# A change to a kernel

A Trainium2 kernel in Tile for eight cores. Each change is traced through the code before it is run; then its result is given, and at the end why.

## The inputs

From the reference program:

~~~python
kernel_name = 'mk_hybrid_d1_jaxref_r8_ef69be'
~~~

The reference program's inputs, by name, type and shape, before any split over the cores:

~~~text
L0_attn_a_hidden_states: bfloat16 [2, 1024, 256]
L0_attn_a_Wq: bfloat16 [256, 256]
L0_attn_a_bq: bfloat16 [256]
L0_attn_a_Wk: bfloat16 [256, 256]
L0_attn_a_bk: bfloat16 [256]
L0_attn_a_Wv: bfloat16 [256, 256]
L0_attn_a_bv: bfloat16 [256]
L0_attn_a_Wo: bfloat16 [256, 256]
L0_attn_a_bo: bfloat16 [256]
L0_attn_b_wq: bfloat16 [256, 256]
L0_attn_b_wk: bfloat16 [256, 64]
L0_attn_b_wv: bfloat16 [256, 64]
L0_attn_b_wo: bfloat16 [256, 256]
L0_ffn_w_gate: bfloat16 [256, 1024]
L0_ffn_w_up: bfloat16 [256, 1024]
L0_ffn_w_down: bfloat16 [1024, 256]
~~~

## The kernel

This version passes the check below.

~~~python
from contextlib import ExitStack, nullcontext
import ml_dtypes
import numpy as np
from concourse import bass, mybir
from concourse.libnrt import (
    PhysicalAddress,
    get_dma_mask_from_physical,
    logical_to_physical_core_id,
)
F32 = mybir.dt.float32
BF16 = mybir.dt.bfloat16
F16 = mybir.dt.float16
I32 = mybir.dt.int32
AF = mybir.ActivationFunctionType
OP = mybir.AluOpType
ENG = mybir.EngineType
P = 128
D = 256
H = 32
HD = 8
EPS = 1e-5
SCALE = 1.0 / float(np.sqrt(8.0))
GROUPS = [list(range(8))]
KVW = 208
def input_shard_spec():
    return {}
def _peer(arm, rank):
    base = arm.logical - arm.logical % 8
    me = int(arm) % 128
    ph = logical_to_physical_core_id(base + rank, arm.node_id_4, trn_type="TRN2") % 128
    return PhysicalAddress.from_phys(ph), get_dma_mask_from_physical(me, ph)
def _split_engines(masks):
    n = 16 // len(masks)
    taken, out = 0, []
    for m in masks:
        free = [e for e in range(16) if (m & ~taken) >> e & 1][:n]
        assert len(free) == n
        s = sum(1 << e for e in free)
        taken |= s
        out.append(s)
    return out, n
def kernel(tc, ins, outs):
    nc = tc.nc
    V, A, G, T, S = nc.vector, nc.scalar, nc.gpsimd, nc.tensor, nc.sync
    x_in = ins["L0_attn_a_hidden_states"]
    out = outs[0]
    bf = ml_dtypes.bfloat16
    j = np.arange(P)[:, None]
    i = np.arange(P)[None, :]
    eye = np.eye(P, dtype=np.float32)
    negd0 = np.where(j < i, -1e10, 0.0).astype(np.float32)
    keep0 = (j >= i).astype(np.float32)
    keep1 = (j < i).astype(np.float32)
    c_tab = nc.inline_tensor(np.concatenate([eye, negd0, keep0, keep1], axis=1).astype(bf), name="ctab")
    c_eyeh = nc.inline_tensor(eye.astype(np.float16), name="eyeh")
    keepw = np.stack([keep1 if (k % 4) > 0 else np.ones_like(keep1) for k in range(8)]).astype(bf)
    c_keepw = nc.inline_tensor(keepw, name="keepw")
    blk = (np.arange(P)[:, None] // HD == np.arange(16)[None, :]).astype(bf)
    c_blk = nc.inline_tensor(blk, name="blk")
    winm = np.zeros((P, 15, P), np.float32)
    winm[:, 7, :] = np.where(i < j, -1e10, 0.0)
    winm[:, 6, :] = np.where(i >= j, -1e10, 0.0)
    c_win = nc.inline_tensor(winm.reshape(P, 15 * P).astype(bf), name="winm")
    jrow = np.tile(np.repeat(3 - np.arange(4), 64), 2).reshape(1, 512)
    c_j = nc.inline_tensor(np.ascontiguousarray(np.broadcast_to(jrow, (P, 512)).astype(np.int32)), name="jtab")
    with ExitStack() as es:
        cp = es.enter_context(tc.sbuf_pool(name="const", bufs=1))
        wp = es.enter_context(tc.sbuf_pool(name="work", bufs=2))
        pp = es.enter_context(tc.sbuf_pool(name="probs", bufs=4))
        ps_s = es.enter_context(tc.psum_pool(name="ps_s", bufs=2))
        ps_m = es.enter_context(tc.psum_pool(name="ps_m", bufs=2))
        ps_pv = es.enter_context(tc.psum_pool(name="ps_pv", bufs=2))
        pid = S.partition_id()
        xt = cp.tile([P, 8, D], BF16, name="xt")
        xrows = x_in[:, :, :].flatten().rearrange("(r f) -> r f", f=D)
        batch_row = (pid // 4) * 1024
        def load_x(s):
            base = ((pid + s) % 4) * 256 + batch_row
            S.dma_start(
                out=xt[:, 2 * s : 2 * s + 2, :],
                in_=xrows[bass.ds(base, 256), :].rearrange("(t p) f -> p t f", p=P),
            )
        def load_w(eng, name, cols):
            t = cp.tile([P, 2, cols], BF16, name="w_" + name)
            eng.dma_start(out=t[:], in_=ins[name].rearrange("(k p) c -> p k c", p=P))
            return t
        def load_col(eng, name):
            t = cp.tile([P, 2], BF16, name="c_" + name)
            with nc.allow_non_contiguous_dma(reason="bias columns"):
                eng.dma_start(out=t[:], in_=ins[name].rearrange("(k p) -> p k", p=P))
            return t
        def load_row(eng, name):
            t = cp.tile([P, D], BF16, name="r_" + name)
            eng.dma_start(out=t[:], in_=ins[name][:].partition_broadcast(P))
            return t
        blkm = cp.tile([P, 16], BF16, name="blkm")
        A.dma_start(out=blkm[:], in_=c_blk[:, :])
        wq = load_w(A, "L0_attn_a_Wq", D)
        load_x(0)
        identh_t = cp.tile([P, P], F16, name="identh")
        S.dma_start(out=identh_t[:], in_=c_eyeh[:, :])
        identh = identh_t[:]
        wk = load_w(S, "L0_attn_a_Wk", D)
        bqc = load_col(S, "L0_attn_a_bq")
        bkc = load_col(S, "L0_attn_a_bk")
        wv = load_w(S, "L0_attn_a_Wv", D)
        bvb = load_row(S, "L0_attn_a_bv")
        load_x(1)
        load_x(2)
        load_x(3)
        xh = cp.tile([64, 4, D], BF16, name="xh")
        S.dma_start(out=xh[:], in_=xrows[bass.ds(pid * 256, 256), :].rearrange("(a p) f -> p a f", p=64))
        bob = load_row(S, "L0_attn_a_bo")
        wg = load_w(S, "L0_ffn_w_gate", 1024)
        wu = load_w(S, "L0_ffn_w_up", 1024)
        wd = cp.tile([P, 2, 4, D], BF16, name="wd")
        S.dma_start(out=wd[:], in_=ins["L0_ffn_w_down"].rearrange("(g p j) c -> p g j c", g=2, p=P))
        jt = cp.tile([P, 512], I32, name="jt")
        S.dma_start(out=jt[:], in_=c_j[:, :])
        wqb0 = load_w(S, "L0_attn_b_wq", D)
        wkb0 = load_w(S, "L0_attn_b_wk", 64)
        wvb = load_w(S, "L0_attn_b_wv", 64)
        ct = cp.tile([P, 4, P], BF16, name="ct")
        S.dma_start(out=ct[:], in_=c_tab[:, :].rearrange("p (a f) -> p a f", a=4))
        ident, nd0, kp0, kp1 = (ct[:, a, :] for a in range(4))
        kpw_t = cp.tile([P, P], BF16, name="kpw_t")
        S.dma_start(out=kpw_t[:], in_=c_keepw[bass.ds(pid, 1), :, :].rearrange("o p f -> (o p) f"))
        woh = cp.tile([P, 2, D], BF16, name="woh")
        wobh = cp.tile([P, 2, D], BF16, name="wobh")
        woa_v = ins["L0_attn_a_Wo"].rearrange("(k i d) n -> i k d n", i=2, d=8)
        wob_v = ins["L0_attn_b_wo"].rearrange("(v c i d) n -> c i v d n", v=8, c=2, i=2)
        for i2 in range(2):
            for c2 in range(2):
                S.dma_start(out=woh[c2 * 64 : c2 * 64 + 64, i2, :], in_=woa_v[i2, c2 * 8 : c2 * 8 + 8])
                S.dma_start(out=wobh[c2 * 64 : c2 * 64 + 64, i2, :], in_=wob_v[c2, i2])
        mhalf = cp.tile([P, 1], F32, name="mhalf")
        G.memset(mhalf[:], -0.5)
        epst = cp.tile([P, 1], F32, name="epst")
        V.memset(epst[:], EPS)
        warm = cp.tile([P, 1], F32, name="warm")
        A.activation(warm[:], epst[:], AF.Sqrt)
        msk = cp.tile([P, 16, 64], BF16, name="msk")
        V.tensor_copy(msk[:], blkm[:].unsqueeze(2).to_broadcast([P, 16, 64]))
        def evac_T(src, n=P, dst=None, tag="xnT"):
            pst = ps_m.tile([P, 2, P], F16, name="ps_t", tag="m")
            for c in range(2):
                T.transpose(pst[:, c, :], src[:, c * P : (c + 1) * P], identh)
            if dst is None:
                dst = wp.tile([P, 2, n], F16, name="xT", tag=tag + str(n))[:]
            V.tensor_copy(dst, pst[:, :, 0:n])
            return dst
        xn_pad = [cp.tile([P, D], F16, name="xn_pad%d" % k) for k in range(3)]
        cT_pad = [cp.tile([P, 192], BF16, name="cT_pad%d" % k) for k in range(2)]
        hb_pad = [cp.tile([P, 9 * 64], BF16, name="hb_pad%d" % k) for k in range(2)]
        turn = {"xn": 0, "cT": 0, "hb": 0}
        def padded(kind, tiles):
            turn[kind] += 1
            return tiles[turn[kind] % len(tiles)]
        newest_xn = [None]
        def stats(xa, n):
            st = wp.tile([n, 6], F32, name="st", tag="st")
            V.bn_stats(st[:], xa)
            mv = wp.tile([n, 2], F32, name="mv", tag="mv")
            V.bn_aggr(mv[:], st[:])
            return mv
        def rstd_pool(mv, n):
            ve = wp.tile([n, 1], F32, name="ve", tag="ve")
            V.tensor_scalar(ve[:], mv[:, 1:2], EPS, None, OP.add)
            r = wp.tile([n, 1], F32, name="r", tag="r")
            G.tensor_tensor(r[:], ve[:], mhalf[0:n, :], OP.pow)
            return r
        def rstd_act(mv, n):
            sd = wp.tile([n, 1], F32, name="sd", tag="sd")
            A.activation(sd[:], mv[:, 1:2], AF.Sqrt, bias=epst[0:n])
            r = wp.tile([n, 1], F32, name="ra", tag="ra")
            V.reciprocal(r[:], sd[:])
            return r
        def normed(xa, mv, r, n):
            xn = wp.tile([P, D], F16, name="xn", tag="xn") if n == P else padded("xn", xn_pad)
            newest_xn[0] = V.tensor_scalar(xn[0:n], xa, mv[:, 0:1], r[:], OP.subtract, OP.mult)
            return xn[:]
        KT = [cp.tile([P, 8, P], BF16, name="KT%d" % c) for c in range(2)]
        VA = cp.tile([P, 8, H, 9], BF16, name="VA")
        QB = [[cp.tile([P, 16, P], BF16, name="QB%d%d" % (h, c)) for c in range(2)] for h in range(2)]
        xbo = cp.tile([64, 4, D], F32, name="xbo")
        def expand_q(dst, q, tok):
            V.tensor_tensor(dst[:, :, tok], q[:, tok].unsqueeze(1).to_broadcast([P, 16, 64]), msk[:], OP.mult)
        HALF = (slice(0, 64), slice(64, P))
        def proj_q(t, xnT, c, eng):
            psq = ps_m.tile([P, P], F32, name="psq", tag="m")
            for kt in range(2):
                T.matmul(psq[:], wq[:, kt, c * P : (c + 1) * P], xnT[:, kt, :], start=kt == 0, stop=kt == 1)
            qs = wp.tile([P, P], BF16, name="qs", tag="qs")
            if eng is A:
                A.activation(qs[:], psq[:], AF.Identity, bias=bqf[:, c : c + 1])
            else:
                V.tensor_scalar(qs[:], psq[:], bqf[:, c : c + 1], None, OP.add)
            return qs
        def proj_k(t, xnT, cs):
            psk = ps_m.tile([P, 2, P], F32, name="psk", tag="m")
            for c in cs:
                for kt in range(2):
                    T.matmul(psk[:, c, :], wk[:, kt, c * P : (c + 1) * P], xnT[:, kt, :],
                             start=kt == 0, stop=kt == 1)
                V.tensor_scalar(KT[c][:, t, :], psk[:, c, :], bkf[:, c : c + 1], None, OP.add)
        def proj_v(t, xnT):
            psv = ps_m.tile([P, D], F32, name="psv", tag="m")
            for kt in range(2):
                T.matmul(psv[:], xnT[:, kt, :], wv[:, kt, :], start=kt == 0, stop=kt == 1)
            V.tensor_tensor(VA[:, t, :, 0:8], psv[:].rearrange("p (h d) -> p h d", d=8),
                            bvb[:].rearrange("p (h d) -> p h d", d=8), OP.add)
        bqf = cp.tile([P, 2], F32, name="bqf")
        bkf = cp.tile([P, 2], F32, name="bkf")
        newest = [None]
        def scores(u):
            sp = ps_s.tile([P, 1024], F32, name="sp", tag="s")
            neg = u["neg"]
            for b in range(2):
                q = u["q"](b)
                dst = sp[:, b * 512 : b * 512 + 512]
                if len(q.shape) == 3:
                    qdst = dst.rearrange("p (h t) -> p h t", h=q.shape[1])
                else:
                    qdst = dst.rearrange("p (v h t) -> p v h t", v=q.shape[1], h=q.shape[2])
                newest[0] = T.matmul(qdst, u["kt"], q, start=True, stop=neg is None)
                if neg is not None:
                    T.matmul(dst.rearrange("p (h t) -> p h t", t=64), ident,
                             neg.unsqueeze(1).to_broadcast([P, 8, 64]), start=False, stop=True)
            u["pr"] = pp.tile([P, 1024], BF16, name="pr", tag="p")
            A.activation(u["pr"][:], sp[:], AF.Exp, scale=SCALE)
            if u["keep"] is not None:
                pr3 = u["pr"][:].rearrange("p (h t) -> p h t", t=64)
                V.tensor_tensor(pr3, pr3, u["keep"].unsqueeze(1).to_broadcast([P, 16, 64]), OP.mult)
        def weigh(u):
            for k in range(8):
                T.matmul(u["out"](k), u["pr"][:, k * P : (k + 1) * P], u["v"](k),
                         start=u["first"] and k == 0, stop=u["last"], skip_group_check=True)
        def keep_warm(n):
            wps = ps_s.tile([P, 512], F32, name="warm_ps", tag="s")
            with tc.issue_after(newest[0].ins):
                for _ in range(n):
                    newest[0] = T.matmul(wps[:], ident, QB[0][0][:, 0:4, :].rearrange("p h t -> p (h t)"),
                                         start=True, stop=True)
        pending = []
        chains = []
        def advance():
            room = 420
            for ch in list(chains):
                if ch not in chains:
                    continue
                ch["wait"] -= 1
                if ch["wait"] <= 0 and (ch["cost"] <= room or ch["urgent"]):
                    room -= ch["cost"]
                    with tc.issue_after(newest[0].ins):
                        step = next(ch["gen"], None)
                    if step is None:
                        chains.remove(ch)
                    else:
                        ch["wait"], ch["cost"] = step
        def finish(*names):
            while any(not names or ch["name"] in names for ch in chains):
                for ch in chains[::-1]:
                    if ch in chains and next(ch["gen"], None) is None:
                        chains.remove(ch)
        lock = [None]
        def hold(me):
            while lock[0] is not None and lock[0] is not me:
                yield 1, 0
            lock[0] = me
        def push(u, lag=2):
            if u is not None:
                scores(u)
                pending.append(u)
            while len(pending) > (lag if u is not None else 0):
                w = pending.pop(0)
                weigh(w)
                if w["after"] is not None:
                    name, gen, urgent = w["after"]()
                    chains.append(dict(name=name, gen=gen(urgent), urgent=urgent, cost=0, wait=0))
            if u is not None:
                advance()
            else:
                last = chains.pop()
                finish(("b", 0), ("b", 1))
                with tc.high_priority():
                    for _ in range(3):
                        next(last["gen"])
                    with tc.issue_after(newest[0].ins), tc.issue_after(newest_xn[0].ins):
                        finish()
                    keep_warm(2)
                    for _ in last["gen"]:
                        pass
        rl_all = cp.tile([P, 8, 16], F32, name="rl_all")
        def attn_out(n, parts, w, xres):
            rl = rl_all[:, n, :]
            cx = wp.tile([P, 16, 8], BF16, name="cxh", tag="cxh")
            for sl, pv in parts:
                V.reciprocal(rl[sl, :], pv[:, :, 8])
            for sl, pv in parts:
                V.tensor_tensor(cx[sl], pv[:, :, 0:8], rl[sl, :].unsqueeze(2).to_broadcast([pv.shape[0], 16, 8]), OP.mult)
            yield 2, 70
            pst = ps_m.tile([P, P], BF16, name="ps_c", tag="m")
            T.transpose(pst[:], cx[:].rearrange("p h d -> p (h d)"), ident)
            cT = padded("cT", cT_pad)
            V.tensor_copy(cT[:, 0:P], pst[:])
            yield 1, 260
            pso = ps_m.tile([P, D], F32, name="pso", tag="m")
            for i2 in range(2):
                newest[0] = T.matmul(pso[:], cT[:, i2 * 64 : i2 * 64 + P], w[:, i2, :], start=i2 == 0, stop=i2 == 1)
            x1 = wp.tile([64, D], F32, name="x1", tag="x1", bufs=4)
            V.tensor_tensor(x1[:], pso[0:64], xres, OP.add)
            return x1
        def ln_T(x1, dst=None, final=False):
            mv = stats(x1, 64)
            r = rstd_act(mv, 64) if final else rstd_pool(mv, 64)
            xn = normed(x1, mv, r, 64)
            yield 4, 130
            return evac_T(xn, 64, dst)
        wg4 = wg[:].rearrange("p k (g q j) -> p k g j q", g=2, j=4)
        wu4 = wu[:].rearrange("p k (g q j) -> p k g j q", g=2, j=4)
        def ffn(x1, dst, final=False, urgent=False):
            hT = yield from ln_T(x1, final=final)
            yield from hold(hT)
            pg = ps_m.tile([P, 2, 4, 64], F32, name="pg", tag="m")
            pu = ps_m.tile([P, 2, 4, 64], F32, name="pu", tag="m")
            fl = lambda t: t[:].rearrange("p g j q -> p (g j q)")
            new = lambda name, dt=F32: wp.tile([P, 2, 4, 64], dt, name=name, tag=name)
            ga = new("ga")
            for dst_ps, w4 in ((pg, wg4), (pu, wu4)):
                for g in range(2):
                    if not urgent or (dst_ps is pg and g == 0):
                        yield 1, 260
                    for jj in range(4):
                        for kt in range(2):
                            mm = T.matmul(dst_ps[:, g, jj, :], w4[:, kt, g, jj, :], hT[:, kt, :],
                                          start=kt == 0, stop=kt == 1)
                if dst_ps is pg:
                    if final:
                        A.activation(fl(ga), fl(pg), AF.Silu)
                    else:
                        th = new("th")
                        A.activation(fl(th), fl(pg), AF.Tanh, scale=0.5)
                        V.scalar_tensor_tensor(fl(ga), fl(th), 1.0, fl(pg), OP.add, OP.mult)
            lock[0] = None
            if final:
                newest[0] = mm
                keep_warm(19)
            hh = new("hh")
            V.tensor_tensor(fl(hh), fl(ga), fl(pu), OP.mult)
            ke = new("ke", I32)
            V.scalar_tensor_tensor(fl(ke), fl(hh).bitcast(I32), 0x7FFFFFFC, jt[:], OP.bitwise_and, OP.bitwise_or)
            kf = ke[:].bitcast(F32)
            mx = wp.tile([P, 2, 2, 64], F32, name="mx", tag="mx")
            V.tensor_tensor(mx[:], kf[:, :, 0:2, :], kf[:, :, 2:4, :], OP.max)
            mn = wp.tile([P, 2, 2, 64], F32, name="mn", tag="mn")
            V.tensor_tensor(mn[:], kf[:, :, 0:2, :], kf[:, :, 2:4, :], OP.min)
            lo = wp.tile([P, 3, 2, 64], F32, name="lo", tag="lo")
            V.tensor_tensor(lo[:, 0], mx[:, :, 0, :], mx[:, :, 1, :], OP.min)
            V.tensor_tensor(lo[:, 1], mn[:, :, 0, :], mn[:, :, 1, :], OP.max)
            V.tensor_tensor(lo[:, 2], lo[:, 0], lo[:, 1], OP.max)
            mk = new("mk")
            V.tensor_tensor(mk[:], kf, lo[:, 2].unsqueeze(2).to_broadcast([P, 2, 4, 64]), OP.is_ge)
            hb = padded("hb", hb_pad)
            V.tensor_tensor(hb[:, 0:512], fl(hh), fl(mk), OP.mult)
            yield 99 if urgent == "late" else 6, 0
            yield from hold(hT)
            pd = ps_m.tile([P, D], F32, name="pd", tag="m")
            for m in range(8):
                if m % 2 == 0 and m > 0 and not urgent:
                    yield 1, 260
                mm = T.matmul(pd[:], hb[:, m * 64 : m * 64 + P], wd[:, m // 4, m % 4, :], start=m == 0, stop=m == 7)
            lock[0] = None
            if urgent == "late":
                newest[0] = mm
            if final:
                V.tensor_tensor(dst, pd[0:64], x1, OP.add)
            else:
                V.scalar_tensor_tensor(dst, pd[0:64], 0.5, x1, OP.mult, OP.add)
        mv0 = stats(xt[:, 0, :], P)
        r0 = rstd_act(mv0, P)
        xT0 = evac_T(normed(xt[:, 0, :], mv0, r0, P), P)
        mv1 = stats(xt[:, 1, :], P)
        r1 = rstd_act(mv1, P)
        V.tensor_copy(bqf[:], bqc[:])
        V.tensor_copy(bkf[:], bkc[:])
        for c in range(2):
            qs0 = proj_q(0, xT0, c, A)
            proj_k(0, xT0, (c,))
            expand_q(QB[0][c], qs0, HALF[0])
            expand_q(QB[0][c], qs0, HALF[1])
        V.memset(VA[:, 0, :, 8:9], 1.0)
        proj_v(0, xT0)
        V.memset(VA[:, 1:8, :, 8:9], 1.0)
        tile_T = {}
        def prep(t):
            mv, r = (mv1, r1) if t == 1 else (None, None)
            if mv is None:
                mv = stats(xt[:, t, :], P)
                r = rstd_pool(mv, P)
            xT = evac_T(normed(xt[:, t, :], mv, r, P), P, tag="xnT1" if t == 1 else "xnT")
            tile_T[t] = xT
            proj_k(t, xT, (0, 1))
            proj_v(t, xT)
        prep(1)
        wqb = cp.tile([P, 2, 2, P], BF16, name="wqb")
        wkb = cp.tile([P, 2, P], BF16, name="wkb")
        kv_own = [cp.tile([P, KVW], BF16, name="kv_own%d" % h) for h in range(2)]
        kv_in = [cp.tile([P, 3, KVW], BF16, name="kv_in%d" % h) for h in range(2)]
        x2 = cp.tile([64, 4, D], F32, name="x2")
        XT2 = [cp.tile([P, 2, P], F16, name="XT2_%d" % h) for h in range(2)]
        QB2 = [[cp.tile([P, 16, P], BF16, name="QC%d%d" % (h, c)) for c in range(2)] for h in range(2)]
        gath = [cp.tile([64, 8, D + (2 if k == 3 else 0)], BF16, name="gath%d" % k) for k in range(4)]
        def prep_rest():
            for k in range(4):
                G.tensor_tensor(xbo[:, k, :], xh[:, k, :], bob[0:64, :], OP.add)
            for kt in range(2):
                for t in range(2):
                    G.tensor_copy(
                        wqb[:, kt, t, :].rearrange("p (i v d) -> p i v d", i=2, d=8),
                        wqb0[:, kt, :].rearrange("p (v t i d) -> p t i v d", t=2, i=2, d=8)[:, t],
                    )
            for u in range(2):
                G.tensor_copy(wkb[:, :, u * 64 : u * 64 + 64], wkb0[:])
            for h in range(2):
                G.memset(kv_own[h][:], 1.0)
            for k in range(3):
                G.memset(xn_pad[k][64:P, :], 0.0)
            for k in range(2):
                G.memset(cT_pad[k][:, P:], 0.0)
                G.memset(hb_pad[k][:, 512:], 0.0)
            for gt in gath:
                G.memset(gt[:], 0.0)
        def exchange_kv(h):
            with tc.collective(replica_groups=GROUPS, shared_outs=[kv_in[h][:]], sems=1, alternate_barrier_sems=True) as cc:
                for arm in tc.SwitchCoreId([ENG.Pool], n=128):
                    me = arm.logical % 8
                    b, r = me // 4, me % 4
                    peers = [(s, _peer(arm, b * 4 + (r - s) % 4)) for s in (1, 2, 3)]
                    masks, n = _split_engines([m for _, (_, m) in peers])
                    cc.remote_dma_fused([
                        bass.RemoteDMATransfer(
                            dma_engine_mask=mk, srcs=[kv_own[h][:]],
                            dsts=[bass.Dst(kv_in[h][:, s - 1, :], rid=pa.rid, pnc=pa.pnc, write_sem=cc.sems[0].sem)],
                            alu_op=bass.HOSTGEN_ALU_COPY,
                        )
                        for (s, (pa, _)), mk in zip(peers, masks)
                    ])
                cc.wait_inc(cc.sems[0], 3 * n, acquire=[kv_in[h][:]])
        def send_out(h, src):
            with tc.collective(replica_groups=GROUPS, shared_outs=[gath[h][:]], sems=1, alternate_barrier_sems=True) as cc:
                for arm in tc.SwitchCoreId([ENG.Pool], n=128):
                    me = arm.logical % 8
                    pa, mask = _peer(arm, 0)
                    cc.remote_dma_fused([
                        bass.RemoteDMATransfer(
                            dma_engine_mask=mask, srcs=[src],
                            dsts=[bass.Dst(gath[h][:, me, :], rid=pa.rid, pnc=pa.pnc, write_sem=cc.sems[0].sem)],
                            alu_op=bass.HOSTGEN_ALU_COPY,
                        )
                    ])
                    if me == 0:
                        base = arm.logical - me
                        n = 0
                        for rr in range(8):
                            phs = logical_to_physical_core_id(base + rr, arm.node_id_4, trn_type="TRN2") % 128
                            n += bin(get_dma_mask_from_physical(phs, int(arm) % 128)).count("1")
                        cc.wait_inc(cc.sems[0], n, acquire=[gath[h][:]])
            ov = out[:, :, :].flatten().rearrange("(k p f) -> p k f", k=8, p=256)
            S.dma_start(out=ov[h * 64 : h * 64 + 64], in_=gath[h][:, :, 0:D])
        def kv_b(h):
            xT = XT2[h]
            ps = ps_m.tile([P, 512], F32, name="pskv", tag="m")
            for kt in range(2):
                T.matmul(ps[:, 0:P], wkb[:, kt, :], xT[:, kt, :], start=kt == 0, stop=kt == 1)
            for kt in range(2):
                T.matmul(ps[:, P : P + 64], xT[:, kt, :], wvb[:, kt, :], start=kt == 0, stop=kt == 1)
            V.tensor_copy(kv_own[h][:, 0:P], ps[:, 0:P])
            V.tensor_copy(kv_own[h][:, P : P + 72].rearrange("p (v e) -> p v e", e=9)[:, :, 0:8],
                          ps[:, P : P + 64].rearrange("p (v d) -> p v d", d=8))
            exchange_kv(h)
        def q_b(k):
            h, tok = k // 2, HALF[k % 2]
            psq = ps_m.tile([P, 2, 64], F32, name="psq2", tag="m")
            for c in range(2):
                for kt in range(2):
                    T.matmul(psq[:, c, :], wqb[:, kt, c, :], XT2[h][:, kt, tok], start=kt == 0, stop=kt == 1)
            qs = wp.tile([P, 2, 64], BF16, name="qs2", tag="qs2")
            V.tensor_copy(qs[:], psq[:])
            for c in range(2):
                V.tensor_tensor(QB2[h][c][:, :, tok], qs[:, c, :].unsqueeze(1).to_broadcast([P, 16, 64]), msk[:], OP.mult)
        def units_a(k, t, pv):
            h, tok = k // 2, HALF[k % 2]
            for c in range(2):
                yield dict(
                    q=lambda b, c=c: QB[h][c][:, b * 8 : b * 8 + 8, tok],
                    kt=KT[c][:, t, :],
                    v=lambda j, c=c: VA[:, t, c * 16 + 2 * j : c * 16 + 2 * j + 2, :].rearrange("p h e -> p (h e)"),
                    out=lambda j, c=c: pv[:, c * 8 + j, :],
                    first=t == 0 and c == 0, last=t == 7, neg=None, keep=None,
                    after=(lambda: (("a", k), lambda urgent: after_a(k, pv, urgent), k == 3)) if t == 7 and c == 1 else None,
                )
        def after_a(k, pv, urgent):
            h, tok = k // 2, HALF[k % 2]
            x1 = yield from attn_out(k, [(HALF[0], pv[0:64, :, 0:9]), (HALF[1], pv[64:P, :, 9:18])], woh, xbo[:, k, :])
            yield from ffn(x1[:], x2[:, k, :], urgent=urgent)
            yield from ln_T(x2[:, k, :], XT2[h][:, :, tok])
            if k % 2 == 1:
                yield 1, 200
                finish(("a", k - 1))
                kv_b(h)
            yield 1, 130
            q_b(k)
        def new_pv():
            return ps_pv.tile([P, 16, 18], F32, name="pv", tag="pv")
        pva = [new_pv(), new_pv()]
        for t in range(4):
            prep(t + 2)
            for k in range(2):
                for u in units_a(k, t, pva[k]):
                    push(u)
        prep(6)
        prep(7)
        prep_rest()
        for k in range(2):
            if k == 1:
                for c in range(2):
                    qs1 = proj_q(1, tile_T[1], c, V)
                    expand_q(QB[1][c], qs1, HALF[0])
                    expand_q(QB[1][c], qs1, HALF[1])
            for t in range(4, 8):
                for u in units_a(k, t, pva[k]):
                    push(u)
        for k in range(2, 4):
            pv = new_pv()
            for t in range(8):
                for u in units_a(k, t, pv):
                    push(u)
        pvb = [ps_pv.tile([P, 2, 16, 9], F32, name="pvb%d" % h, tag="pv") for h in range(2)]
        def units_b(k, kh, slot, first, last):
            h, tok = k // 2, HALF[k % 2]
            src = kv_own[kh][:] if slot == 0 else kv_in[kh][:, slot - 1, :]
            va = src[:, P : P + 72].rearrange("p (v e) -> p v e", e=9)
            keep = None
            if slot == 0 and kh <= h:
                keep = (kp0 if kh == h else kp1)[:, tok]
            elif slot == 3 and h == 0 and kh == 1:
                keep = kpw_t[:, tok]
            neg = None
            if k == 0 and kh == 0 and slot == 0:
                neg, keep = nd0[:, tok], None
            for c in range(2):
                qv = QB2[h][c][:].rearrange("p (i v) t -> p v i t", i=2)
                yield dict(
                    q=lambda b, qv=qv: qv[:, b * 4 : b * 4 + 4, :, tok],
                    kt=src[:, 0:P], v=lambda j: va[:, j, :],
                    out=lambda j, c=c: pvb[h][:, k % 2, c * 8 + j, :],
                    first=first and c == 0, last=last, neg=neg, keep=keep,
                    after=(lambda: (("b", k), lambda urgent: after_b(k, urgent), "late" if k == 2 else False)) if last and c == 1 else None,
                )
        def unsafe_count(dst):
            flat = rl_all[:].rearrange("p a b -> p (a b)")
            lt = cp.tile([P, P], F32, name="flag_lt")
            V.tensor_scalar(lt[:], flat, 1e25, None, OP.is_lt)
            V.scalar_tensor_tensor(lt[:], flat, 1e-30, lt[:], OP.is_gt, OP.mult)
            good = cp.tile([P, 2], F32, name="flag_good")
            for a in range(2):
                V.tensor_reduce(good[:, a : a + 1], lt[:], mybir.AxisListType.X, OP.min)
            goodb = cp.tile([P, 2], BF16, name="flag_goodb")
            V.tensor_copy(goodb[:], good[:])
            ones = cp.tile([P, P], BF16, name="flag_ones")
            V.memset(ones[:], 1.0)
            cnt = ps_m.tile([P, 2], F32, name="flag_cnt", tag="m")
            T.matmul(cnt[:], ones[:], goodb[:], start=True, stop=True)
            V.tensor_scalar(dst, cnt[0:64, :], -1.0, float(P), OP.mult, OP.add)
        def after_b(k, urgent):
            x3 = yield from attn_out(4 + k, [(slice(0, P), pvb[k // 2][:, k % 2])], wobh, x2[:, k, :])
            if k < 3:
                ob = wp.tile([64, D], BF16, name="ob", tag="ob")
            else:
                ob = cp.tile([64, D + 2], BF16, name="ob_last")
                unsafe_count(ob[:, D : D + 2])
            yield from ffn(x3[:], ob[:, 0:D], final=k == 3, urgent=urgent)
            send_out(k, ob[:])
        started = set()
        for k, kh in ((0, 0), (1, 0), (2, 0), (0, 1), (1, 1), (2, 1), (3, 0), (3, 1)):
            for n, slot in enumerate((1, 2, 3, 0) if kh == 0 else (0, 1, 2, 3)):
                finish(("a", k), ("a", 0), ("a", 1))
                if kh == 1:
                    finish(("a", 2), ("a", 3))
                for u in units_b(k, kh, slot, k // 2 not in started, kh == 1 and n == 3):
                    push(u)
                started.add(k // 2)
        push(None)
        bad = cp.tile([1, 1], F32, name="bad")
        V.tensor_reduce(bad[:], gath[3][0:1, :, D], mybir.AxisListType.X, OP.max)
        badi = cp.tile([1, 1], I32, name="badi")
        V.tensor_copy(badi[:], bad[:])
        nbad = nc.values_load(badi[0:1, 0:1], min_val=0, max_val=P)
        def run(gen):
            try:
                while True:
                    next(gen)
            except StopIteration as e:
                return e.value
        with tc.If(nbad > 0, preferred_fallthrough_block=False):
            kts = cp.tile([P, 2, 1024], BF16, name="f_kts")
            qts = cp.tile([P, 2, 1024], BF16, name="f_qts")
            vas = cp.tile([P, 8, D], BF16, name="f_vas")
            x2f = cp.tile([64, 16, D], F32, name="f_x2")
            xf = cp.tile([P, D], BF16, name="f_x")
            xfh = cp.tile([64, 2, D], BF16, name="f_xh")
            xbf = cp.tile([64, 2, D], F32, name="f_xb")
            qe = cp.tile([P, 16, P], BF16, name="f_qe")
            ssb = cp.tile([P, 1024], F32, name="f_s")
            pf = cp.tile([P, 1024], BF16, name="f_p")
            pT = cp.tile([P, 8, P], BF16, name="f_pT")
            mxf = cp.tile([P, 1], F32, name="f_mx")
            lsum = cp.tile([P, H], F32, name="f_l")
            cxf = cp.tile([P, H, 8], BF16, name="f_cx")
            cTf = cp.tile([P, 2, P], BF16, name="f_cT")
            obf = cp.tile([64, D], BF16, name="f_ob")
            xTf = cp.tile([P, 2, P], F16, name="f_xT")
            win = cp.tile([P, 15 * P], BF16, name="f_win")
            S.dma_start(out=win[:], in_=c_win[:, :])
            wof = load_w(S, "L0_attn_a_Wo", D)
            wobf = load_w(S, "L0_attn_b_wo", D)
            def safe_rows(t, n_chunk, kt, v, head, masked, w, res):
                pvf = ps_pv.tile([P, H, 8], F32, name="f_pv", tag="pv")
                for c in range(2):
                    for u in range(2):
                        V.tensor_tensor(qe[:, :, HALF[u]],
                                        qts[:, c, bass.ds(t * P + u * 64, 64)].unsqueeze(1).to_broadcast([P, 16, 64]),
                                        msk[:], OP.mult)
                    for p in range(16):
                        h = head(16 * c + p)
                        sp = ps_s.tile([P, 1024], F32, name="f_sp", tag="s")
                        for b in range(2):
                            T.matmul(sp[:, b * 512 : b * 512 + 512], qe[:, p, :],
                                     kts[:, kt(c), b * 512 : b * 512 + 512], start=True, stop=True)
                        if masked:
                            V.tensor_tensor(ssb[:], sp[:], win[:, bass.ds((7 - t) * P, 1024)], OP.add)
                        else:
                            V.tensor_copy(ssb[:], sp[:])
                        V.tensor_reduce(mxf[:], ssb[:], mybir.AxisListType.X, OP.max)
                        V.tensor_scalar(mxf[:], mxf[:], -SCALE, None, OP.mult)
                        A.activation(pf[:], ssb[:], AF.Exp, bias=mxf[:], scale=SCALE, accum_out=lsum[:, h : h + 1])
                        pst = ps_m.tile([P, 8, P], BF16, name="f_pst", tag="m")
                        for kk in range(8):
                            T.transpose(pst[:, kk, :], pf[:, kk * P : (kk + 1) * P], ident)
                        V.tensor_copy(pT[:], pst[:])
                        for kk in range(8):
                            T.matmul(pvf[:, h, :], pT[:, kk, :], v(kk, h), start=kk == 0, stop=kk == 7)
                V.reciprocal(lsum[:], lsum[:])
                V.tensor_tensor(cxf[:], pvf[:], lsum[:].unsqueeze(2).to_broadcast([P, H, 8]), OP.mult)
                psc = ps_m.tile([P, 2, P], BF16, name="f_psc", tag="m")
                for c in range(2):
                    T.transpose(psc[:, c, :], cxf[:].rearrange("p h d -> p (h d)")[:, c * P : (c + 1) * P], ident)
                V.tensor_copy(cTf[:], psc[:])
                outs_ = []
                for a in range(2):
                    pso = ps_m.tile([64, D], F32, name="f_pso", tag="m")
                    for kk in range(2):
                        T.matmul(pso[:], cTf[:, kk, HALF[a]], w[:, kk, :], start=kk == 0, stop=kk == 1)
                    x1 = wp.tile([64, D], F32, name="x1", tag="x1", bufs=4)
                    V.tensor_tensor(x1[:], pso[:], res(a), OP.add)
                    outs_.append(x1)
                return outs_
            def store_proj(t, dst, wt, bias, n_c):
                for c in range(n_c):
                    psq = ps_m.tile([P, P], F32, name="f_psq", tag="m")
                    for kk in range(2):
                        T.matmul(psq[:], wt(kk, c), xTf[:, kk, :], start=kk == 0, stop=kk == 1)
                    d = dst[:, c, bass.ds(t * P, P)]
                    if bias is None:
                        V.tensor_copy(d, psq[:])
                    else:
                        V.tensor_scalar(d, psq[:], bias[:, c : c + 1], None, OP.add)
            with tc.For_i(0, 2, 1) as b:
                with tc.For_i(0, 8, 1) as t:
                    S.dma_start(out=xf[:], in_=xrows[bass.ds(b * 1024 + t * P, P), :])
                    mv = stats(xf[:], P)
                    r = rstd_pool(mv, P)
                    evac_T(normed(xf[:], mv, r, P), P, xTf[:])
                    store_proj(t, qts, lambda kk, c: wq[:, kk, c * P : (c + 1) * P], bqf, 2)
                    store_proj(t, kts, lambda kk, c: wk[:, kk, c * P : (c + 1) * P], bkf, 2)
                    psv = ps_m.tile([P, D], F32, name="f_psv", tag="m")
                    for kk in range(2):
                        T.matmul(psv[:], xTf[:, kk, :], wv[:, kk, :], start=kk == 0, stop=kk == 1)
                    V.tensor_tensor(vas[:, bass.ds(t, 1), :].rearrange("p o f -> p (o f)"), psv[:], bvb[:], OP.add)
                with tc.For_i(0, 8, 1) as t:
                    S.dma_start(out=xfh[:], in_=xrows[bass.ds(b * 1024 + t * P, P), :].rearrange("(a p) f -> p a f", p=64))
                    for a in range(2):
                        V.tensor_tensor(xbf[:, a, :], xfh[:, a, :], bob[0:64, :], OP.add)
                    x1s = safe_rows(t, 2, lambda c: c, lambda kk, h: vas[:, kk, h * 8 : h * 8 + 8], lambda q: q, False,
                                    wof, lambda a: xbf[:, a, :])
                    for a in range(2):
                        run(ffn(x1s[a][:], x2f[:, bass.ds(2 * t + a, 1), :].rearrange("p o f -> p (o f)")))
                with tc.For_i(0, 8, 1) as t:
                    for a in range(2):
                        run(ln_T(x2f[:, bass.ds(2 * t + a, 1), :].rearrange("p o f -> p (o f)"), xTf[:, :, HALF[a]]))
                    store_proj(t, qts, lambda kk, c: wqb[:, kk, c, :], None, 2)
                    store_proj(t, kts, lambda kk, c: wkb[:, kk, :], None, 1)
                    psv = ps_m.tile([P, 64], F32, name="f_psv", tag="m")
                    for kk in range(2):
                        T.matmul(psv[:], xTf[:, kk, :], wvb[:, kk, :], start=kk == 0, stop=kk == 1)
                    V.tensor_copy(vas[:, bass.ds(t, 1), 0:64].rearrange("p o f -> p (o f)"), psv[:])
                with tc.For_i(0, 8, 1) as t:
                    x1s = safe_rows(t, 2, lambda c: 0, lambda kk, h: vas[:, kk, (h // 4) * 8 : (h // 4) * 8 + 8],
                                    lambda q: 4 * (q % 8) + 2 * (q // 16) + (q % 16) // 8, True, wobf,
                                    lambda a: x2f[:, bass.ds(2 * t + a, 1), :].rearrange("p o f -> p (o f)"))
                    for a in range(2):
                        run(ffn(x1s[a][:], obf[:]))
                        S.dma_start(out=out[:, :, :].flatten().rearrange("(r f) -> r f", f=D)[
                            bass.ds(b * 1024 + t * P + a * 64, 64), :], in_=obf[:])
~~~

## The check

Each version is built for the chip and then run in the instruction-level simulator with its race detector on. The run must end, and the outputs must be finite and agree with the reference within bounds. A version can fail by a data race, a semaphore race, a deadlock, NaN or inf, wrong values, a read of memory that it has not written, or a refusal by the build. The simulator fills memory that was never written with NaN and refuses most reads of bytes that still belong to an earlier tile. Tile gives a tile its slot at its first write; tiles of one tag take their slots in the order in which the code first writes them, while other ready work may be reordered; a deadlock over slots is found when the kernel is built.

## Change 1, to the kernel above

~~~diff
--- before.py
+++ after.py
@@ -316,11 +316,26 @@
             xn = normed(x1, mv, r, 64)
             yield 4, 130
             return evac_T(xn, 64, dst)
+        def send_flag():
+            flat = rl_all[:].rearrange("p a b -> p (a b)")
+            cl = cp.tile([P, P], F32, name="flag_cl")
+            G.tensor_scalar(cl[:], flat, 1e-30, 1e25, OP.max, OP.min)
+            eq = cp.tile([P, P], BF16, name="flag_eq")
+            V.tensor_tensor(eq[:], cl[:], flat, OP.is_equal)
+            cnt = ps_s.tile([P, P], F32, name="flag_cnt", tag="s")
+            T.matmul(cnt[:], ones[:], eq[:], start=True, stop=True)
+            junk = cp.tile([1, P], F32, name="flag_junk")
+            sm = cp.tile([1, 1], F32, name="flag_sum")
+            A.activation(junk[:], cnt[0:1, :], AF.Identity, accum_out=sm[:])
+            A.activation(flag[:], sm[:].to_broadcast([1, 32]), AF.Copy, scale=-1.0, bias=float(P * P))
+            to_rank0(flag[:], flags[:])
         wg4 = wg[:].rearrange("p k (g q j) -> p k g j q", g=2, j=4)
         wu4 = wu[:].rearrange("p k (g q j) -> p k g j q", g=2, j=4)
         def ffn(x1, dst, final=False, urgent=False):
             hT = yield from ln_T(x1, final=final)
             yield from hold(hT)
+            if final:
+                send_flag()
             pg = ps_m.tile([P, 2, 4, 64], F32, name="pg", tag="m")
             pu = ps_m.tile([P, 2, 4, 64], F32, name="pu", tag="m")
             fl = lambda t: t[:].rearrange("p g j q -> p (g j q)")
@@ -409,7 +424,10 @@
         x2 = cp.tile([64, 4, D], F32, name="x2")
         XT2 = [cp.tile([P, 2, P], F16, name="XT2_%d" % h) for h in range(2)]
         QB2 = [[cp.tile([P, 16, P], BF16, name="QC%d%d" % (h, c)) for c in range(2)] for h in range(2)]
-        gath = [cp.tile([64, 8, D + (2 if k == 3 else 0)], BF16, name="gath%d" % k) for k in range(4)]
+        gath = [cp.tile([64, 8, D], BF16, name="gath%d" % k) for k in range(4)]
+        flag = cp.tile([1, 32], F32, name="flag")
+        flags = cp.tile([1, 8, 32], F32, name="flags")
+        ones = cp.tile([P, P], BF16, name="ones")
         def prep_rest():
             for k in range(4):
                 G.tensor_tensor(xbo[:, k, :], xh[:, k, :], bob[0:64, :], OP.add)
@@ -428,8 +446,8 @@
             for k in range(2):
                 G.memset(cT_pad[k][:, P:], 0.0)
                 G.memset(hb_pad[k][:, 512:], 0.0)
-            for gt in gath:
-                G.memset(gt[:], 0.0)
+            G.memset(flags[:], 0.0)
+            G.memset(ones[:], 1.0)
         def exchange_kv(h):
             with tc.collective(replica_groups=GROUPS, shared_outs=[kv_in[h][:]], sems=1, alternate_barrier_sems=True) as cc:
                 for arm in tc.SwitchCoreId([ENG.Pool], n=128):
@@ -446,15 +464,15 @@
                         for (s, (pa, _)), mk in zip(peers, masks)
                     ])
                 cc.wait_inc(cc.sems[0], 3 * n, acquire=[kv_in[h][:]])
-        def send_out(h, src):
-            with tc.collective(replica_groups=GROUPS, shared_outs=[gath[h][:]], sems=1, alternate_barrier_sems=True) as cc:
+        def to_rank0(src, dst):
+            with tc.collective(replica_groups=GROUPS, shared_outs=[dst], sems=1, alternate_barrier_sems=True) as cc:
                 for arm in tc.SwitchCoreId([ENG.Pool], n=128):
                     me = arm.logical % 8
                     pa, mask = _peer(arm, 0)
                     cc.remote_dma_fused([
                         bass.RemoteDMATransfer(
                             dma_engine_mask=mask, srcs=[src],
-                            dsts=[bass.Dst(gath[h][:, me, :], rid=pa.rid, pnc=pa.pnc, write_sem=cc.sems[0].sem)],
+                            dsts=[bass.Dst(dst[:, me, :], rid=pa.rid, pnc=pa.pnc, write_sem=cc.sems[0].sem)],
                             alu_op=bass.HOSTGEN_ALU_COPY,
                         )
                     ])
@@ -464,9 +482,11 @@
                         for rr in range(8):
                             phs = logical_to_physical_core_id(base + rr, arm.node_id_4, trn_type="TRN2") % 128
                             n += bin(get_dma_mask_from_physical(phs, int(arm) % 128)).count("1")
-                        cc.wait_inc(cc.sems[0], n, acquire=[gath[h][:]])
+                        cc.wait_inc(cc.sems[0], n, acquire=[dst])
+        def send_out(h, src):
+            to_rank0(src, gath[h][:])
             ov = out[:, :, :].flatten().rearrange("(k p f) -> p k f", k=8, p=256)
-            S.dma_start(out=ov[h * 64 : h * 64 + 64], in_=gath[h][:, :, 0:D])
+            S.dma_start(out=ov[h * 64 : h * 64 + 64], in_=gath[h][:])
         def kv_b(h):
             xT = XT2[h]
             ps = ps_m.tile([P, 512], F32, name="pskv", tag="m")
@@ -557,29 +577,10 @@
                     first=first and c == 0, last=last, neg=neg, keep=keep,
                     after=(lambda: (("b", k), lambda urgent: after_b(k, urgent), "late" if k == 2 else False)) if last and c == 1 else None,
                 )
-        def unsafe_count(dst):
-            flat = rl_all[:].rearrange("p a b -> p (a b)")
-            lt = cp.tile([P, P], F32, name="flag_lt")
-            V.tensor_scalar(lt[:], flat, 1e25, None, OP.is_lt)
-            V.scalar_tensor_tensor(lt[:], flat, 1e-30, lt[:], OP.is_gt, OP.mult)
-            good = cp.tile([P, 2], F32, name="flag_good")
-            for a in range(2):
-                V.tensor_reduce(good[:, a : a + 1], lt[:], mybir.AxisListType.X, OP.min)
-            goodb = cp.tile([P, 2], BF16, name="flag_goodb")
-            V.tensor_copy(goodb[:], good[:])
-            ones = cp.tile([P, P], BF16, name="flag_ones")
-            V.memset(ones[:], 1.0)
-            cnt = ps_m.tile([P, 2], F32, name="flag_cnt", tag="m")
-            T.matmul(cnt[:], ones[:], goodb[:], start=True, stop=True)
-            V.tensor_scalar(dst, cnt[0:64, :], -1.0, float(P), OP.mult, OP.add)
         def after_b(k, urgent):
             x3 = yield from attn_out(4 + k, [(slice(0, P), pvb[k // 2][:, k % 2])], wobh, x2[:, k, :])
-            if k < 3:
-                ob = wp.tile([64, D], BF16, name="ob", tag="ob")
-            else:
-                ob = cp.tile([64, D + 2], BF16, name="ob_last")
-                unsafe_count(ob[:, D : D + 2])
-            yield from ffn(x3[:], ob[:, 0:D], final=k == 3, urgent=urgent)
+            ob = wp.tile([64, D], BF16, name="ob", tag="ob")
+            yield from ffn(x3[:], ob[:], final=k == 3, urgent=urgent)
             send_out(k, ob[:])
         started = set()
         for k, kh in ((0, 0), (1, 0), (2, 0), (0, 1), (1, 1), (2, 1), (3, 0), (3, 1)):
@@ -591,11 +592,13 @@
                     push(u)
                 started.add(k // 2)
         push(None)
-        bad = cp.tile([1, 1], F32, name="bad")
-        V.tensor_reduce(bad[:], gath[3][0:1, :, D], mybir.AxisListType.X, OP.max)
-        badi = cp.tile([1, 1], I32, name="badi")
-        V.tensor_copy(badi[:], bad[:])
-        nbad = nc.values_load(badi[0:1, 0:1], min_val=0, max_val=P)
+        bad = cp.tile([1, 1], I32, name="bad")
+        tot = cp.tile([1, 4], F32, name="tot")
+        G.tensor_tensor(tot[:], flags[:, 0:4, 0], flags[:, 4:8, 0], OP.add)
+        G.tensor_tensor(tot[:, 0:2], tot[:, 0:2], tot[:, 2:4], OP.add)
+        G.tensor_tensor(tot[:, 0:1], tot[:, 0:1], tot[:, 1:2], OP.add)
+        G.tensor_copy(bad[:], tot[:, 0:1])
+        nbad = nc.values_load(bad[0:1, 0:1], min_val=0, max_val=8 * P * P)
         def run(gen):
             try:
                 while True:
~~~

### Trace

1. The diff, hunk by hunk.
 - `send_flag` is new: Pool clamps `rl_all` into `flag_cl`, Vector compares into `flag_eq`, PE counts into `cnt` (PSUM, tag "s"), and ScalarE sums and negates into `flag` [1, 32]. `to_rank0(flag[:], flags[:])` then sends it.
 - `ffn` calls it when `final`, after `hold(hT)`.
 - `gath` loses its two extra columns. `flag`, `flags` and `ones` are new in pool "const".
 - `prep_rest` drops `G.memset(gt[:], 0.0)` for all four `gath` tiles and adds memsets of `flags` and `ones`.
 - `send_out` splits into `to_rank0` (the collective) and the store, which now reads `gath[h][:]`.
 - `unsafe_count` and `ob_last` go; k = 3 uses the rotating `ob`.
 - The tail sums eight flags on Pool; `max_val` becomes 8·128·128.

2. Names and call time. `send_flag` uses `ones`, `flag`, `flags` and `to_rank0`, all bound later in the same function. The only call with `final=True` comes from `after_b(3)`, traced in `push(None)` after every binding. The fallback calls `ffn` with `final=False`, so no second `flag_cl` is made. Closed.

3. Is all of `rl_all` written before `flat` is read? `attn_out(n, ...)` writes row n: n = 0..3 on both halves of the partitions, n = 4..7 on `slice(0, P)`. In `push(None)`, `finish(("b", 0), ("b", 1))` runs, three `next` calls carry chain 3 past `attn_out` to the yield in `ln_T`, and `finish()` drains chain 2. Row 7 is written in the first of those steps. All 8·16 = 128 columns exist when the Pool instruction is traced. Closed.

4. Are the new operands legal? The Pool operands `cl`, `flat`, `flags`, `tot` and `bad` are all SBUF, so Pool's exclusion from PSUM is respected. The matmul takes bf16 [128,128] twice and writes 128 fp32 columns, 512 bytes, inside one 2 KiB bank. ScalarE reads `cnt[0:1, :]` from PSUM and writes SBUF. Its second activation reads `sm` broadcast to 32 elements, with scale -1 and bias 16384. Nothing here breaks a stated operand rule.

5. Is the count right? A good element gives `eq` = 1, and `ones.T @ eq` puts up to 128 in each column. The row sum is 128·128 = 16384, exact in fp32. `flag` = 16384 − 16384 = 0. An element below 1e-30, above 1e25 or negative is changed by the clamp and gives 0 in `eq`. The eight-way sum folds 4+4, then 2+2, then 1+1, with maximum 131072 = 8·P·P, equal to `max_val`. Values close.

6. PSUM slots, tag "s", two buffers. The code order near the end is last `sp`, `keep_warm(2)`, `cnt`, `keep_warm(19)`. `cnt` takes the slot of the last `sp`, released by its Exp, which is long past because `weigh` and `attn_out` need it. `keep_warm(19)` takes the slot of the two-matmul tile, which waits on no reader. `cnt` itself needs only Pool and Vector results that precede `pg`. No cycle. In tag "m", `flag_cnt` disappears, which only frees a turn.

7. Do the lock and the Pool queue close? `hold(hT)` is passed with the other chains drained, and `send_flag` has no yield. On Pool, the `send_out(2)` collective comes before the flag collective and `send_out(3)` after it. Rank 0's wait for the flags needs each rank's `flag`, which depends on nothing in `send_out(3)`. All ranks trace the same collective order. No wait cycle is visible.

8. Semaphore count of the flag transfer. Rank 0 waits for n, the sum over eight ranks of the mask bit counts, exactly as for `gath`; the senders use `mask` from `_peer(arm, 0)`, whose bits are those counted. The source is one partition of 128 bytes rather than 64 rows. How `remote_dma_fused` divides one row over the mask's engines is not printed; the Trainium skill does not say. `flag` is 32 words wide, which gives an even share for up to 16 engines. No fault follows from the printed lines.

9. `ob` reuse. Tag "ob" has two slots, so k = 2 takes the slot of k = 0 and k = 3 the slot of k = 1. The source reads are declared through `srcs=[src]`, and Tile releases a slot only after all its accessors. The Vector write for k = 3 therefore waits on `send_out(1)`'s source read. Closed.

10. Who writes `flags` on each core? `G.memset(flags[:], 0.0)` writes all eight rows everywhere. On rank 0 the eight arms write `dst[:, me, :]`, me = 0..7, over them. On ranks 1..7 the zeros stay, so `nbad` = 0 there and the `If` is skipped. The memset precedes the collective that lists `flags` in `shared_outs`. Closed.

11. The same question for `gath`. On rank 0, me = 0..7 fill `gath[h][:, 0..7, :]`, 64 partitions by 8·256 columns, so every byte read by the store exists. On ranks 1..7 every destination is `pa` = rank 0, so nothing arrives in the local `gath`. Before the change `G.memset(gt[:], 0.0)` wrote these bytes; it is gone. Is the store confined to rank 0? It is not: `S.dma_start(out=ov[h * 64 : h * 64 + 64], in_=gath[h][:])` stands after the collective, outside `SwitchCoreId` and outside `if me == 0`. All eight cores run it.

12. Follow that on rank 1, h = 0. `gath[0]` has no writer. The simulator's fill for unwritten memory is NaN, so the DMA reads 64·8·256 NaN elements and writes them into rank 1's `out`; h = 1, 2, 3 repeat this, and that core's whole output becomes NaN. `shared_outs` and `acquire` can give Tile a declared write, and so a slot, but put no bytes there. Before the change rank 1 stored zeros, which are finite though not the result, so the comparison of values presumably uses rank 0. Whether the finiteness test also covers the other ranks' outputs is not printed.

13. Space. `gath[3]` shrinks by 32 bytes, `ob_last` (516) goes, and `flags` 1024, `flag` 128, `flag_junk` 512 and `flag_eq` 256 come; about 1.3 KiB net. A rough sum of all pools is near 190 KiB of the about 208 KiB usable that the Trainium skill's page "SBUF — State Buffer" gives. Closed.

14. Weighing. The flag path closes in values, slots, order and operands, apart from the unseen split of a one-row transfer. The one certain defect is the unguarded store of a `gath` that ranks 1..7 never write: it happens on every schedule, and it turns stored zeros into stored NaN. It shows as a non-finite output unless only rank 0 is inspected, in which case the version passes. The forecast is NaN in an output, with considerable room for a pass.

Verdict before the run: it produces NaN or inf (chance of passing: 42 in 100).

### Result

The version read memory that it had not written, or went out of bounds.

~~~text
concourse.bass_interp.WorkerFailure: Worker process crashed during simulation: 3 (exit code 1), 6 (exit code 1), 7 (exit code 1)
Worker 3 raised RuntimeError: Attempt to read data for sbuf tensor gath0_277 (id: 77) accessed memory that's uninitialized
(The other workers' errors are in this exception's `raised`, and on stderr.)
~~~

## Trying a fix

Steps 11 and 12 found this fault. The message's `gath0_277` is `gath[0]`, read by the store in `send_out(0)`; workers 3, 6 and 7 crashed, and worker 3's error is the one printed. Restoring the dropped memset loop covers all four tiles that share this slip.

~~~diff
--- before.py
+++ after.py
@@ -447,4 +447,6 @@
                 G.memset(cT_pad[k][:, P:], 0.0)
                 G.memset(hb_pad[k][:, 512:], 0.0)
+            for gt in gath:
+                G.memset(gt[:], 0.0)
             G.memset(flags[:], 0.0)
             G.memset(ones[:], 1.0)
~~~

Every core again writes all of `gath[0]` to `gath[3]` before the collectives, in the order that the passing kernel used, so ranks 1 to 7 store zeros. The tiles are already allocated, so no space and no semaphore count changes. What remains is the flag path, whose one-row transfer and late collective the crash may have hidden. That leaves a moderate risk. Chance of passing: 85 in 100.

The patched version passed the check.

The run confirms that the restored memsets let every core's store read written bytes; the patched version was not run on a chip. The patch cures the fault by giving ranks 1 to 7 zeros to store. It gives up one part of the change, the removal of the `gath` memsets, and keeps the flag path. Another place to mend is the store itself, confined to the core that receives; no run tested that.

## Why change 1 failed

Bytes of an SBUF tile that a core's store reads must first have been written in that core's memory, by the core itself or by a peer. The stated check refuses a read of memory never written, and `shared_outs` and `acquire` put no bytes there. Before the change the memset in `prep_rest` protected the store on the ranks that no peer writes.

On a chip (not run) those ranks would store leftover SBUF contents into their own `out`, while rank 0's `gath` is filled either way. Zeros there pass, so those values are likely not compared.

The trace in hindsight. The store was found, but the outcome named was not: NaN in an output was forecast, and the read itself was refused. Step 11 decided it with "outside `if me == 0`".

Step 12 is false in "so the DMA reads 64·8·256 NaN elements and writes them": the count, 131072, is right, but the read stops the run. So is "that core's whole output becomes NaN" in that step, and "it turns stored zeros into stored NaN" in step 14: the refused read left no such values to store. Step 14 is also false in "It shows as a non-finite output unless only rank 0 is inspected, in which case the version passes": the refusal comes before any output is inspected, and it does not depend on which outputs are inspected.

Step 13 is false in "near 190 KiB": the printed tiles add up to more than 200 KiB; the run reached simulation, so they fit. Step 8 left the one-row split open. The patched version keeps that transfer and passed, which shows that its count closes in the simulator but not how the row is divided. The doubt about which ranks are inspected stays open.

To carry over. When a change removes a memset of a receive buffer, list for each rank who writes it and whether that rank still reads it; a store outside the receiver's guard runs on ranks that get nothing, and the simulator refuses that read before any NaN can reach an output.
